# A change to a kernel

A Trainium2 kernel in Tile for eight cores. Each change is traced through the code before it is run; then its result is given, and at the end why.

## The inputs

From the reference program:

~~~python
kernel_name = 'mk_prb_d2_jaxref_r8_9daaf6'
~~~

The reference program's inputs, by name, type and shape, before any split over the cores:

~~~text
L0_attn_encodings: bfloat16 [8, 512, 128]
L0_attn_attn_w: bfloat16 [384, 128]
L0_attn_attn_b: bfloat16 [384]
L0_attn_out_w: bfloat16 [128, 128]
L0_attn_out_b: bfloat16 [128]
L0_ffn_w_fc: bfloat16 [512, 128]
L0_ffn_b_fc: bfloat16 [512]
L0_ffn_w_proj: bfloat16 [128, 512]
L0_ffn_b_proj: bfloat16 [128]
L1_attn_Wq: bfloat16 [128, 128]
L1_attn_Wkv: bfloat16 [256, 128]
L1_attn_Wo: bfloat16 [128, 128]
L1_ffn_Wg: bfloat16 [8, 128, 512]
L1_ffn_Wu: bfloat16 [8, 128, 512]
L1_ffn_Wd: bfloat16 [8, 512, 128]
~~~

## The kernel

This version passes the check below.

~~~python
import ml_dtypes
import numpy as np
import concourse.tile as tile
from concourse import mybir
F32 = mybir.dt.float32
BF16 = mybir.dt.bfloat16
I32 = mybir.dt.int32
AF = mybir.ActivationFunctionType
ALU = mybir.AluOpType
AX = mybir.AxisListType
P = 128
T = 4
H = 16
NE = 8
FT = 4
SCALE = 8.0 ** -0.5
LN_EPS = 1e-5
DEN_EPS = 1e-8
EXP_SET = "natural_log_exp_and_others"
GROUP = [list(range(8))]
MB = 3
def input_shard_spec():
    return {"L0_attn_encodings": (("core_a", "core_b", "hbm"), None, None)}
def _consts():
    ident = np.eye(P, dtype=np.float32)
    p = np.arange(P)
    mask = np.zeros((P, 4, P), np.float32)
    for j in range(4):
        mask[(p // 8) % 4 == j, j, :] = 1.0
    return np.concatenate([ident, mask.reshape(P, 4 * P)], axis=1).astype(ml_dtypes.bfloat16)
def kernel(tc, ins, outs):
    nc = tc.nc
    out = outs[0]
    x_in = ins["L0_attn_encodings"]
    cst_d = nc.inline_tensor(_consts(), name="kconsts")
    import contextlib
    with contextlib.ExitStack() as ctx:
        cp = ctx.enter_context(tc.sbuf_pool(name="cp", bufs=1))
        wk = ctx.enter_context(tc.sbuf_pool(name="wk", bufs=4))
        pp = ctx.enter_context(tc.sbuf_pool(name="pp", bufs=7))
        ps_s = ctx.enter_context(tc.psum_pool(name="ps_s", bufs=2))
        ps_v = ctx.enter_context(tc.psum_pool(name="ps_v", bufs=1))
        ps_m = ctx.enter_context(tc.psum_pool(name="ps_m", bufs=MB))
        ctx.enter_context(tc.manual_schedule())
        def ct(name, shape, dt=BF16):
            return cp.tile(shape, dt, name=name)
        xb = ct("xb", [P, T, P])
        nc.sync.dma_start(out=xb[:], in_=x_in[0].rearrange("(t p) d -> p t d", p=P))
        w0 = ct("w0", [P, 4, P])
        nc.sync.dma_start(out=w0[:, 0:3, :], in_=ins["L0_attn_attn_w"].rearrange("(c p) i -> p c i", p=P))
        cst = ct("cst", [P, 5 * P])
        nc.sync.dma_start(out=cst[:], in_=cst_d[:, :])
        ident = cst[:, 0:P]
        mask3 = cst[:, P:].rearrange("p (j q) -> p j q", j=4)
        brow = ct("brow", [1, 9 * P])
        def row(name):
            return ins[name].rearrange("(o n) -> o n", o=1)
        nc.sync.dma_start(out=brow[:, 0 : 3 * P], in_=row("L0_attn_attn_b"))
        wfc = ct("wfc", [P, T, P])
        nc.sync.dma_start(out=wfc[:], in_=ins["L0_ffn_w_fc"].rearrange("(t p) d -> p t d", p=P))
        nc.sync.dma_start(out=brow[:, 3 * P : 7 * P], in_=row("L0_ffn_b_fc"))
        wpj = ct("wpj", [P, 4 * P])
        nc.sync.dma_start(out=wpj[:], in_=ins["L0_ffn_w_proj"][:, :])
        nc.sync.dma_start(out=w0[:, 3, :], in_=ins["L0_attn_out_w"][:, :])
        nc.sync.dma_start(out=brow[:, 7 * P : 8 * P], in_=row("L0_ffn_b_proj"))
        nc.sync.dma_start(out=brow[:, 8 * P :], in_=row("L0_attn_out_b"))
        w1 = ct("w1", [P, 4, P])
        nc.sync.dma_start(out=w1[:, 0, :], in_=ins["L1_attn_Wq"][:, :])
        nc.sync.dma_start(out=w1[:, 1:3, :], in_=ins["L1_attn_Wkv"].rearrange("(c p) d -> p c d", p=P))
        nc.sync.dma_start(out=w1[:, 3, :], in_=ins["L1_attn_Wo"][:, :])
        wg = ct("wg", [P, NE, FT * P])
        wu = ct("wu", [P, NE, FT * P])
        wd = ct("wd", [P, NE, FT, P])
        nc.sync.dma_start(out=wu[:], in_=ins["L1_ffn_Wu"].rearrange("e d f -> d e f"))
        nc.sync.dma_start(out=wg[:], in_=ins["L1_ffn_Wg"].rearrange("e d f -> d e f"))
        nc.sync.dma_start(out=wd[:], in_=ins["L1_ffn_Wd"].rearrange("e (p c) d -> p e c d", c=FT))
        nc.scalar.preload_act_table_set(EXP_SET)
        epst = ct("epst", [P, 1], F32)
        nc.vector.memset(epst[:], LN_EPS)
        ones = ct("ones", [P, 4 * P])
        nc.vector.memset(ones[:], 1.0)
        one1 = ones[0:1, 0:P]
        held = [0]
        def mtile(name, dt=F32):
            held[0] += 1
            assert held[0] <= MB, name
            return ps_m.tile([P, 512 if dt == F32 else 1024], dt, name=name, tag="m")
        def mfree():
            held[0] -= 1
        def room(k=1):
            return held[0] + k <= MB
        bg = []
        def add(prio, gen):
            bg.append([prio, len(bg), gen])
            bg.sort(key=lambda g: (g[0], g[1]))
        def slot(width=3):
            for g in list(bg[:width]):
                try:
                    next(g[2])
                except StopIteration:
                    bg.remove(g)
        def drain(pred):
            n = 0
            while not pred():
                slot(4)
                n += 1
                assert n < 2000
        done = set()
        def transposes(pt, srcs):
            for i, s in enumerate(srcs):
                nc.tensor.transpose(pt[:, i * P : (i + 1) * P], s, ident)
        def quant_scale(src3, nb, nm):
            am = wk.tile([P, nb], F32, name=f"am_{nm}", tag="am", bufs=4)
            nc.vector.tensor_reduce(am[:], src3, axis=AX.X, op=ALU.max, apply_absolute_value=True)
            yield
            nc.vector.tensor_scalar(am[:], am[:], 2.0**-126, None, op0=ALU.max)
            ai = am[:].bitcast(I32)
            yield
            nc.vector.tensor_scalar(ai, ai, 0x7F800000, None, op0=ALU.bitwise_and)
            yield
            mg = wk.tile([P, nb], F32, name=f"mg_{nm}", tag="mg", bufs=4)
            nc.vector.tensor_scalar(mg[:], am[:], 1.5 * 2.0**20, None, op0=ALU.mult)
            yield
            return mg
        def quant(dst3, src3, nb, nm, e1, e2):
            mg = yield from quant_scale(src3, nb, nm)
            mb = mg[:].unsqueeze(2).broadcast_to([P, nb, 32])
            tmp = wk.tile([P, nb, 32], F32, name=f"qt_{nm}", tag="qt", bufs=4)
            e1.tensor_tensor(tmp[:], src3, mb, op=ALU.add)
            yield
            e2.tensor_tensor(dst3, tmp[:], mb, op=ALU.subtract)
            yield
        def b32(ap):
            return ap.rearrange("p (b k) -> p b k", k=32)
        def flat(t3):
            return t3[:].rearrange("p c d -> p (c d)")
        def bn(src, mv, nm):
            st = wk.tile([P, 6], F32, name=f"st_{nm}", tag="st", bufs=4)
            nc.vector.bn_stats(st[:], src)
            nc.vector.bn_aggr(mv, st[:])
        w0T = ct("w0T", [P, 4, P])
        w1T = ct("w1T", [P, 4, P])
        wTs = [w0T, w1T]
        xnT = [ct(f"xnT{l}", [P, T * P]) for l in range(2)]
        kT = [ct(f"kT{l}", [P, T * P]) for l in range(2)]
        qm = [ct(f"qm{l}", [P, T, 4 * P]) for l in range(2)]
        va = [ct(f"va{l}", [P, T, H * 9]) for l in range(2)]
        for l in range(2):
            nc.gpsimd.memset(va[l][:], 1.0)
        xn = ct("xn", [P, T, P], F32)
        xnb = ct("xnb", [P, T, P])
        xq = ct("xq", [P, T * P])
        xqT = ct("xqT", [P, T * P])
        wfq = ct("wfq", [P, T, P])
        wfT = ct("wfT", [P, T * P])
        wpq = ct("wpq", [P, 4 * P])
        wpT = ct("wpT", [P, 4, P])
        hg = ct("hg", [P, T, 512], F32)
        xres = ct("xres", [P, T, P], F32)
        x1 = ct("x1", [P, T, P], F32)
        y1 = ct("y1", [P, T, P], F32)
        rec = ct("rec", [P, 2, T, H], F32)
        qb = brow[0:1, 0 : 3 * P].rearrange("o (h c d) -> o c h d", h=H, c=3)
        def mm_k(l, t, n):
            pk = mtile(f"pk{l}_{t}")
            sl = slice(t * P, (t + n) * P)
            if l == 0:
                nc.tensor.matmul(pk[:, 0 : n * P], bq2[0:1, P : 2 * P], ones[0:1, 0 : n * P], start=True, stop=False)
            nc.tensor.matmul(pk[:, 0 : n * P], wTs[l][:, 1, :], xnT[l][:, sl], start=l == 1, stop=True)
            return pk
        def mm_q(l, t, n):
            pq = mtile(f"pq{l}_{t}")
            sl = slice(t * P, (t + n) * P)
            if l == 0:
                nc.tensor.matmul(pq[:, 0 : n * P], bq2[0:1, 0:P], ones[0:1, 0 : n * P], start=True, stop=False)
            nc.tensor.matmul(pq[:, 0 : n * P], wTs[l][:, 0, :], xnT[l][:, sl], start=l == 1, stop=True)
            return pq
        def mm_v(l, t, n):
            pv = mtile(f"pvv{l}_{t}")
            for i in range(n):
                o = pv[:, i * P : (i + 1) * P]
                if l == 0:
                    nc.tensor.matmul(o, one1, bq2[0:1, 2 * P :], start=True, stop=False)
                nc.tensor.matmul(o, xnT[l][:, (t + i) * P : (t + i + 1) * P], wTs[l][:, 2, :], start=l == 1, stop=True)
            return pv
        def ev_k(l, t, n, pk, eng):
            dst = kT[l][:, t * P : (t + n) * P]
            eng(dst, pk[:, 0 : n * P])
            mfree()
        def ev_q(l, t, pq, i):
            pqb = pq[:, i * P : (i + 1) * P].unsqueeze(1).broadcast_to([P, 4, P])
            nc.vector.tensor_tensor(qm[l][:, t + i, :].rearrange("p (j q) -> p j q", j=4), pqb, mask3, op=ALU.mult)
        def ev_v(l, t, n, pv, eng):
            o = va[l][:, t : t + n, :].rearrange("p t (h e) -> p (t h) e", e=9)[:, :, 0:8]
            eng(o, pv[:, 0 : n * P].rearrange("p (th e) -> p th e", e=8))
            mfree()
        dve_copy = nc.vector.tensor_copy
        act_copy = nc.scalar.copy
        bq2 = ct("bq2", [1, 3 * P])
        mv0 = ct("mv0", [P, T, 2], F32)
        rs0 = ct("rs0", [P, T], F32)
        nc.gpsimd.tensor_copy(bq2[:].rearrange("o (c h d) -> o c h d", c=3, h=H), qb)
        pw = mtile("pw0", BF16)
        transposes(pw, [w0[:, c, :] for c in range(3)])
        bn(xb[:, 0, :], mv0[:, 0, :], "x0")
        nc.scalar.activation(rs0[:, 0:1], mv0[:, 0:1, 1], AF.Ln, bias=epst[:])
        nc.scalar.activation(rs0[:, 0:1], rs0[:, 0:1], AF.Exp, scale=-0.5)
        for t in range(1, T):
            bn(xb[:, t, :], mv0[:, t, :], f"x{t}")
        nc.scalar.activation(rs0[:, 1:], mv0[:, 1:, 1], AF.Ln, bias=epst[:])
        nc.scalar.activation(rs0[:, 1:], rs0[:, 1:], AF.Exp, scale=-0.5)
        nc.scalar.copy(w0T[:, 0:3, :].rearrange("p c (h d) -> p c h d", h=H), pw[:, 0 : 3 * P].rearrange("p (h c d) -> p c h d", h=H, c=3))
        mfree()
        def ln0(dst, t):
            nc.vector.tensor_scalar(dst[:, t, :], xb[:, t, :], mv0[:, t, 0:1], rs0[:, t : t + 1], op0=ALU.subtract, op1=ALU.mult)
        ln0(xnb, 0)
        px = mtile("px0", BF16)
        transposes(px, [xnb[:, 0, :]])
        act_copy(xnT[0][:, 0:P], px[:, 0:P])
        mfree()
        ln0(xnb, 1)
        q0, k0 = mm_q(0, 0, 1), mm_k(0, 0, 1)
        ev_q(0, 0, q0, 0)
        mfree()
        ev_k(0, 0, 1, k0, act_copy)
        v0 = mm_v(0, 0, 1)
        ev_v(0, 0, 1, v0, act_copy)
        def g_qkv0(t, n):
            for i in range(n):
                if t + i > 1:
                    ln0(xnb, t + i)
            yield
            while not room():
                yield
            px = mtile(f"px{t}", BF16)
            transposes(px, [xnb[:, t + i, :] for i in range(n)])
            yield
            dve_copy(xnT[0][:, t * P : (t + n) * P], px[:, 0 : n * P])
            mfree()
            yield
            while not room(2):
                yield
            pq, pk = mm_q(0, t, n), mm_k(0, t, n)
            yield
            for i in range(n):
                ev_q(0, t, pq, i)
                yield
            mfree()
            ev_k(0, t, n, pk, dve_copy)
            done.add(("qk0", t))
            yield
            while not room():
                yield
            pv = mm_v(0, t, n)
            yield
            ev_v(0, t, n, pv, dve_copy)
            for i in range(n):
                done.add(("qkv0", t + i))
        def g_xq():
            for t in range(T):
                ln0(xn, t)
                yield
            yield from quant(b32(xq[:]), b32(flat(xn)), 16, "xq", nc.vector, nc.vector)
            while not room():
                yield
            px = mtile("pxq", BF16)
            transposes(px, [xq[:, t * P : (t + 1) * P] for t in range(T)])
            yield
            dve_copy(xqT[:], px[:, 0 : 4 * P])
            mfree()
            done.add("xq")
        def g_wf():
            yield from quant(b32(flat(wfq)), b32(flat(wfc)), 16, "wf", nc.gpsimd, nc.gpsimd)
            yield
            while not room():
                yield
            px = mtile("pwf", BF16)
            transposes(px, [wfq[:, c, :] for c in range(4)])
            yield
            dve_copy(wfT[:], px[:, 0 : 4 * P])
            mfree()
            done.add("wf")
        def g_res():
            while not room():
                yield
            pb = mtile("pb")
            nc.tensor.matmul(pb[:, 0:P], one1, brow[0:1, 7 * P : 8 * P], start=True, stop=False)
            nc.tensor.matmul(pb[:, 0:P], one1, brow[0:1, 8 * P :], start=False, stop=True)
            yield
            bbc = ct("bbc", [P, P], F32)
            dve_copy(bbc[:], pb[:, 0:P])
            mfree()
            yield
            for t in range(T):
                nc.gpsimd.tensor_tensor(xres[:, t, :], xb[:, t, :], bbc[:], op=ALU.add)
                yield
            done.add("res")
        def g_wT(src, dst, key):
            while not room():
                yield
            px = mtile(f"p{key}", BF16)
            transposes(px, src)
            yield
            dve_copy(dst, px[:, 0 : len(src) * P])
            mfree()
            done.add(key)
        def g_wp():
            yield from quant(b32(wpq[:]), b32(wpj[:]), 16, "wp", nc.gpsimd, nc.gpsimd)
            yield
            yield from g_wT([wpq[:, c * P : (c + 1) * P] for c in range(4)], flat(wpT), "wp")
        def g_ffn(t):
            hq = wk.tile([P, 512], BF16, name=f"hq{t}", tag="hq")
            yield from quant(b32(hq[:]), b32(hg[:, t, :]), 16, f"h{t}", nc.vector, nc.vector)
            while not (room() and "wp" in done and "res" in done):
                yield
            px = mtile(f"phT{t}", BF16)
            transposes(px, [hq[:, c * P : (c + 1) * P] for c in range(4)])
            yield
            hT = wk.tile([P, 512], BF16, name=f"hT{t}", tag="hT")
            dve_copy(hT[:], px[:, 0 : 4 * P])
            mfree()
            yield
            while not room():
                yield
            pj = mtile(f"pj{t}")
            for c in range(4):
                nc.tensor.matmul(pj[:, 0:P], hT[:, c * P : (c + 1) * P], wpT[:, c, :], start=(c == 0), stop=(c == 3))
            yield
            nc.vector.tensor_tensor(xres[:, t, :], pj[:, 0:P], xres[:, t, :], op=ALU.add)
            mfree()
            done.add(("ffn", t))
        pvt = {}
        def norm(l, t):
            pv = pvt.pop((l, t))
            p9 = pv[:, 0 : H * 9].rearrange("p (h e) -> p h e", e=9)
            rsl = rec[:, l, t, :]
            if l == 1:
                dsl = wk.tile([P, H], F32, name=f"den{t}", tag="den")
                nc.vector.tensor_copy(dsl[:], p9[:, :, 8])
                nc.vector.scalar_tensor_tensor(dsl[:], dsl[:], DEN_EPS, dsl[:], op0=ALU.mult, op1=ALU.add)
                nc.vector.reciprocal(rsl, dsl[:])
            else:
                nc.vector.reciprocal(rsl, p9[:, :, 8])
            o = wk.tile([P, P], BF16, name=f"ao{l}_{t}", tag="ao")
            nc.vector.tensor_tensor(o[:].rearrange("p (h e) -> p h e", e=8), p9[:, :, 0:8], rsl.unsqueeze(2).broadcast_to([P, H, 8]), op=ALU.mult)
            return o
        def g_chain(l, t, o):
            while not room():
                yield
            px = mtile(f"poT{l}{t}", BF16)
            transposes(px, [o[:]])
            yield
            oT = wk.tile([P, P], BF16, name=f"aoT{l}_{t}", tag="aoT")
            dve_copy(oT[:], px[:, 0:P])
            mfree()
            yield
            while not (room() and ("ow" if l == 0 else "w1") in done and (l == 1 or ("ffn", t) in done)):
                yield
            pa = mtile(f"pa{l}{t}")
            nc.tensor.matmul(pa[:, 0:P], oT[:], wTs[l][:, 3, :], start=True, stop=True)
            yield
            if l == 1:
                nc.vector.tensor_tensor(y1[:, t, :], pa[:, 0:P], x1[:, t, :], op=ALU.add)
                mfree()
                done.add(("y1", t))
                return
            nc.vector.tensor_tensor(x1[:, t, :], pa[:, 0:P], xres[:, t, :], op=ALU.add)
            mfree()
            mv = wk.tile([P, 2], F32, name=f"mv1_{t}", tag="mv1")
            bn(x1[:, t, :], mv[:], f"y{t}")
            yield
            rs = wk.tile([P, 1], F32, name=f"rs1_{t}", tag="rs1")
            nc.scalar.activation(rs[:], mv[:, 1:2], AF.Ln, bias=epst[:])
            yield
            nc.scalar.activation(rs[:], rs[:], AF.Exp, scale=-0.5)
            yield
            xn1 = wk.tile([P, P], BF16, name=f"xn1_{t}", tag="xn1")
            nc.vector.tensor_scalar(xn1[:], x1[:, t, :], mv[:, 0:1], rs[:], op0=ALU.subtract, op1=ALU.mult)
            yield
            while not (room() and "w1" in done):
                yield
            px = mtile(f"px1{t}", BF16)
            transposes(px, [xn1[:]])
            yield
            dve_copy(xnT[1][:, t * P : (t + 1) * P], px[:, 0:P])
            mfree()
            done.add(("xn1T", t))
            yield
            while not room(2):
                yield
            pq, pk = mm_q(1, t, 1), mm_k(1, t, 1)
            yield
            ev_q(1, t, pq, 0)
            mfree()
            ev_k(1, t, 1, pk, dve_copy)
            done.add(("qk1", t))
            yield
            while not room():
                yield
            pv = mm_v(1, t, 1)
            yield
            ev_v(1, t, 1, pv, dve_copy)
            done.add(("qkv1", t))
            for u in PRE:
                add(30 + t, g_upre(t, u))
        upre = {}
        PRE = (1, 3)
        def mm_gate(dst, w, e, t):
            we = w[:, e, :].rearrange("p (f c) -> p c f", c=FT)
            xt = xnT[1][:, t * P : (t + 1) * P]
            for c in range(FT):
                nc.tensor.matmul(dst[:, c * P : (c + 1) * P], we[:, c, :], xt, start=True, stop=True)
        def g_upre(t, u):
            up = ct(f"upre{t}_{u}", [P, 2, 512])
            for ii in range(2):
                while not room():
                    yield
                pu = mtile(f"pu{t}_{u}_{ii}")
                mm_gate(pu, wu, 2 * u + ii, t)
                yield
                dve_copy(up[:, ii, :], pu[:])
                mfree()
                yield
            upre[(t, u)] = up
        units = []
        for l in range(2):
            for t in range(T):
                for n, kt in enumerate([t] + list(range(t))):
                    for u in range(2):
                        units.append((l, t, kt, u))
        def qk(unit):
            l, t, kt, u = unit
            drain(lambda: (l, t) == (0, 0) or (f"qk{l}", t) in done or (f"qkv{l}", t) in done)
            sc = ps_s.tile([P, 2, 512], F32, name=f"sc{l}_{t}_{kt}_{u}", tag="sc")
            for ii in range(2):
                r = slice(32 * (2 * u + ii), 32 * (2 * u + ii) + 32)
                nc.tensor.matmul(sc[:, ii, :], kT[l][r, kt * P : (kt + 1) * P], qm[l][r, t, :], start=True, stop=True)
            return sc
        left = {}
        for un in units:
            left[un[:2]] = left.get(un[:2], 0) + 1
        def pv_mm(unit, pe):
            l, t, kt, u = unit
            drain(lambda: (l, t) == (0, 0) or (f"qkv{l}", t) in done)
            first = (l, t) not in pvt
            if first:
                pvt[(l, t)] = ps_v.tile([P, 512], F32, name=f"pv{l}_{t}", tag="pv")
            pv = pvt[(l, t)]
            left[(l, t)] -= 1
            for ii in range(2):
                for j in range(4):
                    h = 4 * (2 * u + ii) + j
                    nc.tensor.matmul(pv[:, h * 9 : h * 9 + 9], pe[:, ii, j * P : (j + 1) * P], va[l][:, kt, h * 9 : h * 9 + 9], start=first, stop=left[(l, t)] == 0 and ii == 1 and j == 3, skip_group_check=True)
                    first = False
            if left[(l, t)] == 0:
                o = norm(l, t)
                add(t if l == 0 else 20 + t, g_chain(l, t, o))
        add(10, g_qkv0(1, 1))
        add(11, g_xq())
        add(12, g_wf())
        add(13, g_qkv0(2, 2))
        add(14, g_wT([w0[:, 3, :]], w0T[:, 3, :], "ow"))
        add(15, g_wp())
        add(15, g_res())
        add(16, g_wT([w1[:, c, :] for c in range(4)], flat(w1T), "w1"))
        def gelu_phase():
            drain(lambda: "xq" in done and "wf" in done and held[0] == 0)
            for t in range(T):
                pf = ps_m.tile([P, 512], F32, name=f"pf{t}", tag="m")
                nc.tensor.matmul(pf[:], one1, brow[0:1, 3 * P : 7 * P], start=True, stop=False)
                nc.tensor.matmul(pf[:], xqT[:, t * P : (t + 1) * P], wfT[:], start=False, stop=True)
                nc.scalar.activation(hg[:, t, :], pf[:], AF.Gelu)
                add(17, g_ffn(t))
            nc.scalar.preload_act_table_set(EXP_SET)
        pend = []
        nxt = qk(units[0])
        for n, un in enumerate(units):
            if un == (0, 2, 2, 0):
                gelu_phase()
            sc = nxt
            if n + 1 < len(units):
                nxt = qk(units[n + 1])
            l, t, kt, u = un
            pe = pp.tile([P, 2, 512], BF16, name=f"pe{l}_{t}_{kt}_{u}", tag="pe")
            nc.scalar.activation(pe[:], sc[:], AF.Exp, scale=SCALE)
            age = 1
            if kt == t:
                pe3 = pe[:].rearrange("p a (j q) -> p (a j) q", q=P)
                nc.gpsimd.affine_select(pe3, pe3, pattern=[[0, 8], [1, P]], compare_op=ALU.is_ge, fill=0.0, base=0, channel_multiplier=-1)
                age = 3
            slot()
            pend.append((n + age, un, pe))
            for p in [p for p in pend if p[0] <= n]:
                pend.remove(p)
                pv_mm(p[1], p[2])
            slot()
        every = [ct(f"ev{t}", [P, 8, P]) for t in range(T)]
        outv = out.rearrange("r (t p) d -> t p r d", p=P)
        munits = [(t, u) for t in range(T) for u in range(NE // 2)]
        def gate(unit):
            t, u = unit
            drain(lambda: ("xn1T", t) in done)
            gp = ps_s.tile([P, 2, 512], F32, name=f"gp{t}_{u}", tag="sc")
            for ii in range(2):
                mm_gate(gp[:, ii, :], wg, 2 * u + ii, t)
            return gp
        pys = {}
        def down(unit, hh):
            t, u = unit
            if t not in pys:
                pys[t] = ps_v.tile([P, 512], F32, name=f"py{t}", tag="pv")
            py = pys[t]
            for ii in range(2):
                e = 2 * u + ii
                for c in range(FT):
                    nc.tensor.matmul(py[:, 0:P], hh[:, ii, c * P : (c + 1) * P], wd[:, e, c, :], start=(e == 0 and c == 0), stop=(e == NE - 1 and c == FT - 1))
            if u == NE // 2 - 1:
                drain(lambda: ("y1", t) in done)
                ob = wk.tile([P, P], BF16, name=f"ob{t}", tag="ob", bufs=4)
                nc.vector.tensor_tensor(ob[:], py[:, 0:P], y1[:, t, :], op=ALU.add)
                with tc.collective(replica_groups=GROUP, shared_outs=[every[t][:]], sems=1) as cc:
                    (recv,) = cc.sems
                    cc.remote_dma_broadcast_einops(every[t][:], ob[:], remote_sem=recv, repeat="R p f -> S p R f")
                    cc.wait_inc(recv, 16, acquire=[every[t][:]])
                nc.sync.dma_start(out=outv[t], in_=every[t][:])
        for p in list(pend):
            slot()
            pv_mm(p[1], p[2])
        nxt = gate(munits[0])
        prev = None
        for n, un in enumerate(munits):
            t, u = un
            gp = nxt
            sg = wk.tile([P, 2, 512], BF16, name=f"sg{t}_{u}", tag="sg", bufs=3)
            nc.scalar.activation(sg[:], gp[:], AF.Silu)
            if n + 1 < len(munits):
                nxt = gate(munits[n + 1])
            slot()
            hh = wk.tile([P, 2, 512], BF16, name=f"hh{t}_{u}", tag="hh", bufs=3)
            if u in PRE:
                drain(lambda: (t, u) in upre)
                nc.vector.tensor_tensor(flat(hh), flat(sg), flat(upre[(t, u)]), op=ALU.mult)
            else:
                for ii in range(2):
                    drain(lambda: room())
                    up = mtile(f"up{t}_{u}_{ii}")
                    mm_gate(up, wu, 2 * u + ii, t)
                    nc.vector.tensor_tensor(hh[:, ii, :], sg[:, ii, :], up[:], op=ALU.mult)
                    mfree()
            if prev is not None:
                down(*prev)
            slot()
            prev = (un, hh)
        down(*prev)
        assert not bg, bg
~~~

## The check

Each version is built for the chip and then run in the instruction-level simulator with its race detector on. The run must end, and the outputs must be finite and agree with the reference within bounds. A version can fail by a data race, a semaphore race, a deadlock, NaN or inf, wrong values, a read of memory that it has not written, or a refusal by the build. The simulator fills memory that was never written with NaN and refuses most reads of bytes that still belong to an earlier tile. Tile gives a tile its slot at its first write; tiles of one tag take their slots in the order in which the code first writes them, while other ready work may be reordered; a deadlock over slots is found when the kernel is built.

## Change 1, to the kernel above

~~~diff
--- before.py
+++ after.py
@@ -41,7 +41,6 @@
         ps_s = ctx.enter_context(tc.psum_pool(name="ps_s", bufs=2))
         ps_v = ctx.enter_context(tc.psum_pool(name="ps_v", bufs=1))
         ps_m = ctx.enter_context(tc.psum_pool(name="ps_m", bufs=MB))
-        ctx.enter_context(tc.manual_schedule())
         def ct(name, shape, dt=BF16):
             return cp.tile(shape, dt, name=name)
         xb = ct("xb", [P, T, P])
@@ -80,31 +79,18 @@
         ones = ct("ones", [P, 4 * P])
         nc.vector.memset(ones[:], 1.0)
         one1 = ones[0:1, 0:P]
-        held = [0]
         def mtile(name, dt=F32):
-            held[0] += 1
-            assert held[0] <= MB, name
             return ps_m.tile([P, 512 if dt == F32 else 1024], dt, name=name, tag="m")
         def mfree():
-            held[0] -= 1
+            pass
         def room(k=1):
-            return held[0] + k <= MB
-        bg = []
-        def add(prio, gen):
-            bg.append([prio, len(bg), gen])
-            bg.sort(key=lambda g: (g[0], g[1]))
-        def slot(width=3):
-            for g in list(bg[:width]):
-                try:
-                    next(g[2])
-                except StopIteration:
-                    bg.remove(g)
-        def drain(pred):
-            n = 0
-            while not pred():
-                slot(4)
-                n += 1
-                assert n < 2000
+            return True
+        def run(gen):
+            for _ in gen:
+                pass
+        def after(inst, *before):
+            for o in before:
+                tc.add_manual_dep(inst.ins, o.ins.name, mybir.DependencyInfo(mybir.DependencyClass.NoSync, mybir.DependencyReason.DATA), reason="order")
         done = set()
         def transposes(pt, srcs):
             for i, s in enumerate(srcs):
@@ -230,16 +216,12 @@
                 if t + i > 1:
                     ln0(xnb, t + i)
             yield
-            while not room():
-                yield
             px = mtile(f"px{t}", BF16)
             transposes(px, [xnb[:, t + i, :] for i in range(n)])
             yield
             dve_copy(xnT[0][:, t * P : (t + n) * P], px[:, 0 : n * P])
             mfree()
             yield
-            while not room(2):
-                yield
             pq, pk = mm_q(0, t, n), mm_k(0, t, n)
             yield
             for i in range(n):
@@ -249,8 +231,6 @@
             ev_k(0, t, n, pk, dve_copy)
             done.add(("qk0", t))
             yield
-            while not room():
-                yield
             pv = mm_v(0, t, n)
             yield
             ev_v(0, t, n, pv, dve_copy)
@@ -261,8 +241,6 @@
                 ln0(xn, t)
                 yield
             yield from quant(b32(xq[:]), b32(flat(xn)), 16, "xq", nc.vector, nc.vector)
-            while not room():
-                yield
             px = mtile("pxq", BF16)
             transposes(px, [xq[:, t * P : (t + 1) * P] for t in range(T)])
             yield
@@ -272,8 +250,6 @@
         def g_wf():
             yield from quant(b32(flat(wfq)), b32(flat(wfc)), 16, "wf", nc.gpsimd, nc.gpsimd)
             yield
-            while not room():
-                yield
             px = mtile("pwf", BF16)
             transposes(px, [wfq[:, c, :] for c in range(4)])
             yield
@@ -281,8 +257,6 @@
             mfree()
             done.add("wf")
         def g_res():
-            while not room():
-                yield
             pb = mtile("pb")
             nc.tensor.matmul(pb[:, 0:P], one1, brow[0:1, 7 * P : 8 * P], start=True, stop=False)
             nc.tensor.matmul(pb[:, 0:P], one1, brow[0:1, 8 * P :], start=False, stop=True)
@@ -296,8 +270,6 @@
                 yield
             done.add("res")
         def g_wT(src, dst, key):
-            while not room():
-                yield
             px = mtile(f"p{key}", BF16)
             transposes(px, src)
             yield
@@ -311,8 +283,6 @@
         def g_ffn(t):
             hq = wk.tile([P, 512], BF16, name=f"hq{t}", tag="hq")
             yield from quant(b32(hq[:]), b32(hg[:, t, :]), 16, f"h{t}", nc.vector, nc.vector)
-            while not (room() and "wp" in done and "res" in done):
-                yield
             px = mtile(f"phT{t}", BF16)
             transposes(px, [hq[:, c * P : (c + 1) * P] for c in range(4)])
             yield
@@ -320,8 +290,6 @@
             dve_copy(hT[:], px[:, 0 : 4 * P])
             mfree()
             yield
-            while not room():
-                yield
             pj = mtile(f"pj{t}")
             for c in range(4):
                 nc.tensor.matmul(pj[:, 0:P], hT[:, c * P : (c + 1) * P], wpT[:, c, :], start=(c == 0), stop=(c == 3))
@@ -345,8 +313,6 @@
             nc.vector.tensor_tensor(o[:].rearrange("p (h e) -> p h e", e=8), p9[:, :, 0:8], rsl.unsqueeze(2).broadcast_to([P, H, 8]), op=ALU.mult)
             return o
         def g_chain(l, t, o):
-            while not room():
-                yield
             px = mtile(f"poT{l}{t}", BF16)
             transposes(px, [o[:]])
             yield
@@ -354,8 +320,6 @@
             dve_copy(oT[:], px[:, 0:P])
             mfree()
             yield
-            while not (room() and ("ow" if l == 0 else "w1") in done and (l == 1 or ("ffn", t) in done)):
-                yield
             pa = mtile(f"pa{l}{t}")
             nc.tensor.matmul(pa[:, 0:P], oT[:], wTs[l][:, 3, :], start=True, stop=True)
             yield
@@ -377,8 +341,6 @@
             xn1 = wk.tile([P, P], BF16, name=f"xn1_{t}", tag="xn1")
             nc.vector.tensor_scalar(xn1[:], x1[:, t, :], mv[:, 0:1], rs[:], op0=ALU.subtract, op1=ALU.mult)
             yield
-            while not (room() and "w1" in done):
-                yield
             px = mtile(f"px1{t}", BF16)
             transposes(px, [xn1[:]])
             yield
@@ -386,8 +348,6 @@
             mfree()
             done.add(("xn1T", t))
             yield
-            while not room(2):
-                yield
             pq, pk = mm_q(1, t, 1), mm_k(1, t, 1)
             yield
             ev_q(1, t, pq, 0)
@@ -395,14 +355,10 @@
             ev_k(1, t, 1, pk, dve_copy)
             done.add(("qk1", t))
             yield
-            while not room():
-                yield
             pv = mm_v(1, t, 1)
             yield
             ev_v(1, t, 1, pv, dve_copy)
             done.add(("qkv1", t))
-            for u in PRE:
-                add(30 + t, g_upre(t, u))
         upre = {}
         PRE = (1, 3)
         def mm_gate(dst, w, e, t):
@@ -413,8 +369,6 @@
         def g_upre(t, u):
             up = ct(f"upre{t}_{u}", [P, 2, 512])
             for ii in range(2):
-                while not room():
-                    yield
                 pu = mtile(f"pu{t}_{u}_{ii}")
                 mm_gate(pu, wu, 2 * u + ii, t)
                 yield
@@ -430,7 +384,6 @@
                         units.append((l, t, kt, u))
         def qk(unit):
             l, t, kt, u = unit
-            drain(lambda: (l, t) == (0, 0) or (f"qk{l}", t) in done or (f"qkv{l}", t) in done)
             sc = ps_s.tile([P, 2, 512], F32, name=f"sc{l}_{t}_{kt}_{u}", tag="sc")
             for ii in range(2):
                 r = slice(32 * (2 * u + ii), 32 * (2 * u + ii) + 32)
@@ -441,7 +394,6 @@
             left[un[:2]] = left.get(un[:2], 0) + 1
         def pv_mm(unit, pe):
             l, t, kt, u = unit
-            drain(lambda: (l, t) == (0, 0) or (f"qkv{l}", t) in done)
             first = (l, t) not in pvt
             if first:
                 pvt[(l, t)] = ps_v.tile([P, 512], F32, name=f"pv{l}_{t}", tag="pv")
@@ -454,52 +406,72 @@
                     first = False
             if left[(l, t)] == 0:
                 o = norm(l, t)
-                add(t if l == 0 else 20 + t, g_chain(l, t, o))
-        add(10, g_qkv0(1, 1))
-        add(11, g_xq())
-        add(12, g_wf())
-        add(13, g_qkv0(2, 2))
-        add(14, g_wT([w0[:, 3, :]], w0T[:, 3, :], "ow"))
-        add(15, g_wp())
-        add(15, g_res())
-        add(16, g_wT([w1[:, c, :] for c in range(4)], flat(w1T), "w1"))
+                ready[(l, t)] = o
+                flush()
+        run(g_qkv0(1, 1))
+        run(g_xq())
+        run(g_wf())
+        run(g_qkv0(2, 1))
         def gelu_phase():
-            drain(lambda: "xq" in done and "wf" in done and held[0] == 0)
+            gl = []
             for t in range(T):
-                pf = ps_m.tile([P, 512], F32, name=f"pf{t}", tag="m")
+                pf = mtile(f"pf{t}")
                 nc.tensor.matmul(pf[:], one1, brow[0:1, 3 * P : 7 * P], start=True, stop=False)
                 nc.tensor.matmul(pf[:], xqT[:, t * P : (t + 1) * P], wfT[:], start=False, stop=True)
-                nc.scalar.activation(hg[:, t, :], pf[:], AF.Gelu)
-                add(17, g_ffn(t))
-            nc.scalar.preload_act_table_set(EXP_SET)
+                gl.append(nc.scalar.activation(hg[:, t, :], pf[:], AF.Gelu))
+                after(gl[-1], gl[-2] if t else last_act[0])
+            pre = nc.scalar.preload_act_table_set(EXP_SET)
+            after(pre, gl[-1])
+            phase[0] = pre
+        hooks = {
+            6: [gelu_phase, g_wT([w0[:, 3, :]], w0T[:, 3, :], "ow"), g_res(), g_wp(), g_wT([w1[:, c, :] for c in range(4)], flat(w1T), "w1"), g_ffn(0)],
+            7: [g_qkv0(3, 1)],
+            9: [g_ffn(1)],
+            12: [g_ffn(2)],
+            15: [g_ffn(3)],
+            24: [g_upre(0, PRE[0])],
+            25: [g_upre(0, PRE[1])],
+            28: [g_upre(1, PRE[0])],
+            29: [g_upre(1, PRE[1])],
+            33: [g_upre(2, PRE[0])],
+            34: [g_upre(2, PRE[1])],
+            36: [g_upre(3, PRE[0])],
+            37: [g_upre(3, PRE[1])],
+        }
+        phase, last_act = [None], [None]
+        ready = {}
+        def flush():
+            for key in sorted(ready):
+                if key[0] == 1 or ("ffn", key[1]) in done:
+                    run(g_chain(*key, ready.pop(key)))
         pend = []
         nxt = qk(units[0])
         for n, un in enumerate(units):
-            if un == (0, 2, 2, 0):
-                gelu_phase()
+            for hk in hooks.get(n, []):
+                if callable(hk):
+                    hk()
+                else:
+                    run(hk)
+            flush()
             sc = nxt
             if n + 1 < len(units):
                 nxt = qk(units[n + 1])
             l, t, kt, u = un
             pe = pp.tile([P, 2, 512], BF16, name=f"pe{l}_{t}_{kt}_{u}", tag="pe")
-            nc.scalar.activation(pe[:], sc[:], AF.Exp, scale=SCALE)
-            age = 1
+            last_act[0] = nc.scalar.activation(pe[:], sc[:], AF.Exp, scale=SCALE)
+            if phase[0] is not None:
+                after(last_act[0], phase[0])
             if kt == t:
                 pe3 = pe[:].rearrange("p a (j q) -> p (a j) q", q=P)
                 nc.gpsimd.affine_select(pe3, pe3, pattern=[[0, 8], [1, P]], compare_op=ALU.is_ge, fill=0.0, base=0, channel_multiplier=-1)
-                age = 3
-            slot()
-            pend.append((n + age, un, pe))
-            for p in [p for p in pend if p[0] <= n]:
-                pend.remove(p)
-                pv_mm(p[1], p[2])
-            slot()
+            for p in pend:
+                pv_mm(*p)
+            pend = [(un, pe)]
         every = [ct(f"ev{t}", [P, 8, P]) for t in range(T)]
         outv = out.rearrange("r (t p) d -> t p r d", p=P)
         munits = [(t, u) for t in range(T) for u in range(NE // 2)]
         def gate(unit):
             t, u = unit
-            drain(lambda: ("xn1T", t) in done)
             gp = ps_s.tile([P, 2, 512], F32, name=f"gp{t}_{u}", tag="sc")
             for ii in range(2):
                 mm_gate(gp[:, ii, :], wg, 2 * u + ii, t)
@@ -515,7 +487,6 @@
                 for c in range(FT):
                     nc.tensor.matmul(py[:, 0:P], hh[:, ii, c * P : (c + 1) * P], wd[:, e, c, :], start=(e == 0 and c == 0), stop=(e == NE - 1 and c == FT - 1))
             if u == NE // 2 - 1:
-                drain(lambda: ("y1", t) in done)
                 ob = wk.tile([P, P], BF16, name=f"ob{t}", tag="ob", bufs=4)
                 nc.vector.tensor_tensor(ob[:], py[:, 0:P], y1[:, t, :], op=ALU.add)
                 with tc.collective(replica_groups=GROUP, shared_outs=[every[t][:]], sems=1) as cc:
@@ -523,33 +494,28 @@
                     cc.remote_dma_broadcast_einops(every[t][:], ob[:], remote_sem=recv, repeat="R p f -> S p R f")
                     cc.wait_inc(recv, 16, acquire=[every[t][:]])
                 nc.sync.dma_start(out=outv[t], in_=every[t][:])
-        for p in list(pend):
-            slot()
-            pv_mm(p[1], p[2])
+        for p in pend:
+            pv_mm(*p)
         nxt = gate(munits[0])
         prev = None
         for n, un in enumerate(munits):
             t, u = un
             gp = nxt
             sg = wk.tile([P, 2, 512], BF16, name=f"sg{t}_{u}", tag="sg", bufs=3)
-            nc.scalar.activation(sg[:], gp[:], AF.Silu)
+            sl = nc.scalar.activation(sg[:], gp[:], AF.Silu)
+            after(sl, last_act[0])
             if n + 1 < len(munits):
                 nxt = gate(munits[n + 1])
-            slot()
             hh = wk.tile([P, 2, 512], BF16, name=f"hh{t}_{u}", tag="hh", bufs=3)
             if u in PRE:
-                drain(lambda: (t, u) in upre)
                 nc.vector.tensor_tensor(flat(hh), flat(sg), flat(upre[(t, u)]), op=ALU.mult)
             else:
                 for ii in range(2):
-                    drain(lambda: room())
                     up = mtile(f"up{t}_{u}_{ii}")
                     mm_gate(up, wu, 2 * u + ii, t)
                     nc.vector.tensor_tensor(hh[:, ii, :], sg[:, ii, :], up[:], op=ALU.mult)
                     mfree()
             if prev is not None:
                 down(*prev)
-            slot()
             prev = (un, hh)
         down(*prev)
-        assert not bg, bg
~~~

### Trace

1. Hunks in order.
 - `tc.manual_schedule()` goes, so ready work may be reordered.
 - `held`, `bg`, `add`, `slot` and `drain` go; `mfree` and `room` become inert; `run` and `after` appear.
 - The `room` waits leave every generator (tag "m", 3 banks), as do the `done` waits in `g_ffn` and `g_chain`. `g_chain` no longer queues `g_upre`.
 - `qk` and `pv_mm` lose their drains; `pv_mm` stores `ready[(l, t)]` and calls `flush`.
 - `g_qkv0(2, 2)` splits into `(2, 1)` and `(3, 1)`.
 - `gelu_phase` uses `mtile` and gets NoSync edges; a `hooks` table places the rest.
 - `pend` now holds one unit, so tag "pe" has fewer live tiles.
 - `gate`, `down` and the expert loop lose drains and slots; Silu gets an edge.

2. Names. Do any calls to `add`, `slot`, `drain`, `bg` or `held` survive? Every such line in the generators, in `qk`, `pv_mm`, `gate`, `down` and in both loops is a minus line. `ready`, `phase` and `last_act` are assigned after `pv_mm` and `gelu_phase` are defined, but before the first call of either. Entries of `hooks` are generators, which are not callable, or `gelu_phase`, so `callable(hk)` separates them. Generator bodies run only in `run`.

3. Unit numbers. Layer 0: t=0 is 0-1, t=1 is 2-5, t=2 is 6-11, t=3 is 12-19. Layer 1: 20-21, 22-25, 26-31, 32-39. Trip n traces `qk(units[n+1])`, the exp of unit n, and `pv_mm` of unit n-1.

4. Layer 0 producers. `qk(units[2])` is traced at n=1, after `run(g_qkv0(1, 1))`. `qk(units[6])` at n=5 follows `g_qkv0(2, 1)`. `qk(units[12])` at n=11 follows hook 7, `g_qkv0(3, 1)`. With n=1, `g_qkv0` calls `ln0(xnb, 3)` for t=3 because `t + i > 1`. All four column blocks of `kT[0]`, `qm[0]` and `va[0]` are therefore written in trace order before their reads.

5. FFN and chains. Is a result read before its producer is traced, now that `done` waits are gone?
 - Hook 6 order: gelu, "ow", res, wp, "w1", ffn(0). `hg`, `wpT`, `xres`, `w0T[:, 3]` and `w1T` exist before `g_ffn(0)` ends. `xqT` and `wfT` come from the `run` calls before the loop.
 - `norm(0, 0)` is at n=2. `flush` holds it, since `("ffn", 0)` is not done, and the flush at n=6 runs the chain.
 - `norm(0, 1)` is at n=6; ffn(1) and the chain are at n=9.
 - `norm(0, 2)` is at n=12, after hook 12, so its own flush runs the chain.
 - `norm(0, 3)` is at n=20, with ffn(3) done at 15.
 Closed by `if key[0] == 1 or ("ffn", key[1]) in done`.

6. Layer 1 reads. `qk(units[20])` at n=19 needs chain 0 (n=6). `qk(units[22])` at 21 needs chain 1 (n=9). `qk(units[26])` at 25 needs chain 2 (n=12). `qk(units[32])` at 31 needs chain 3 (n=20). `g_upre(3, ...)` at 36 and 37 reads `xnT[1]` columns from n=20. All eight `(t, u)` keys for u in (1, 3) appear in hooks 24 to 37, before the expert loop. `y1` for t=3 is written in the final `for p in pend`, ahead of `gate(munits[0])`.

7. `flush` pops from `ready` while iterating. `sorted(ready)` makes a list first, and `g_chain` never touches `ready`. Closed.

8. Slots in trace order.
 - Tag "m", 3 slots: the most at once is pq and pk, two; `ev_q` and `ev_k` are traced before `mm_v`. Each pf is read by its gelu before the next.
 - Tag "sc", 2 slots of two banks: unit n and n+1; the exp of n is traced before `qk(n+2)`. The gates follow the same pattern.
 - Tag "pv", 1 slot: `norm` reads it in the same call as the last matmul; the next (l, t) starts later. `py` ends with `ob` before the next t.
 - Tag "ao", 4 slots: at n=6, the flush frees o(0,0) before `norm(0, 1)` makes the next.
 - "hh" and "sg", 3 slots each: at most two and one live in trace order. "pe", 7 slots: two live.
 Banks are 4+1+3 = 8, unchanged.

9. Can reordering deadlock these slots? First writes of one tag keep code order, and step 8 shows the code order itself fits. The earliest untraced-order instruction still pending has all its predecessors finished, hence a free slot. The new edges must also point backward: gelu 0 to exp of unit 5, each gelu to the one before, preload to gelu 3, exps from unit 6 on to the preload, Silu to the last exp. `last_act[0]` is set by n=6. No edge points forward, so no cycle. The argument order in `after`, dependent first and earlier name second, agrees with an edge that runs from the later instruction to the earlier one.

10. PSUM accumulation under reordering. In `pv_mm` only the first matmul of a (l, t) has `start=True`; the 15 other heads rely on cleared bits in other columns. The Trainium skill's PSUM page says a first matmul clears the bits of the whole bank over its quadrants, so if a head 8 matmul passed the head 0 start, that head's partial sum would be lost. Does anything keep them in order? Dependencies inside one PSUM tensor are kept by bank, not by bytes, and a pair on TensorE gets queue order. All these writes are in one bank of one tile, so the start stays first. The skill's TensorE page says MATMULs start and complete in program order, so queue order suffices where no differing row tiles share a bank. These use K=128, the full rows. This is the riskiest place of the change.

11. Row tiles in `qk`: K=32 slices start at rows 0/32 or 64/96, and `sc[:, ii, :]` puts each in its own bank. The slot's next user waits for the exp that reads it. No two row tiles meet in a bank.

12. Table sets. Layer 0 chain Ln and Exp carry no edge against the Gelu run, so one may fall between Gelus, or after a Silu. The skill's ScalarE page says the compiler puts a load before every activation that needs one; the preload then only affects time. Whether the preload returns an object with `.ins` is not printed; `after(pre, gl[-1])` needs it. That remains a small build risk.

13. Split of `g_qkv0(2, 2)`: `pq2` and `pq3` are now one block each, slices `0:P`, and bias `ones[0:1, 0:P]` matches. Values are unchanged.

14. In-place `affine_select` on `pe`: `pv_mm` used to wait three trips on the diagonal, now one. That age was pacing; the matmul reads `pe` after a tracked gpsimd write, so it waits for it. Likewise `va` memset before `ev_v`, and `xres` gpsimd add before the vector add, share tiles and are tracked.

15. Collectives. The block is unchanged, with `every[t]` distinct per t, and `cc.wait_inc(recv, 16, acquire=...)` before the store of the same tile. `ob` has four slots for four t, so no broadcast source is reused. All cores trace the same program. How the block's ready signals move under free scheduling is not printed.

16. Weighing. Every read has a producer earlier in trace order, slot use fits in trace order, and the edges go backward. The riskiest access is the single-start accumulation in tag "pv", closed by bank-level ordering within `pvt[(l, t)]`. Leftover doubts are the preload's return value and the collective under free scheduling. The version is expected to pass.

Verdict before the run: it passes the check (chance of passing: 79 in 100).

### Result

The version passed the check.

## Why change 1 passed

A near version read memory that it had not written, or went out of bounds:

~~~text
concourse.bass_interp.WorkerFailure: Worker process crashed during simulation: 1 (exit code 1), 2 (exit code 1), 3 (exit code 1), 4 (exit code 1), 5 (exit code 1), 6 (exit code 1), 7 (exit code 1), 8 (exit code 1)
Worker 1 raised RuntimeError: Attempt to read data for sbuf tensor w0T_143 (id: 18) accessed memory that's uninitialized
(The other workers' errors are in this exception's `raised`, and on stderr.)
~~~

From that version to this one:

~~~diff
--- before.py
+++ after.py
@@ -407,5 +407,6 @@
             if left[(l, t)] == 0:
                 o = norm(l, t)
-                run(g_chain(l, t, o))
+                ready[(l, t)] = o
+                flush()
         run(g_qkv0(1, 1))
         run(g_xq())
@@ -424,7 +425,7 @@
             phase[0] = pre
         hooks = {
-            6: [gelu_phase, g_wT([w0[:, 3, :]], w0T[:, 3, :], "ow"), g_res(), g_wp(), g_ffn(0)],
+            6: [gelu_phase, g_wT([w0[:, 3, :]], w0T[:, 3, :], "ow"), g_res(), g_wp(), g_wT([w1[:, c, :] for c in range(4)], flat(w1T), "w1"), g_ffn(0)],
             7: [g_qkv0(3, 1)],
-            9: [g_ffn(1), g_wT([w1[:, c, :] for c in range(4)], flat(w1T), "w1")],
+            9: [g_ffn(1)],
             12: [g_ffn(2)],
             15: [g_ffn(3)],
@@ -439,4 +440,9 @@
         }
         phase, last_act = [None], [None]
+        ready = {}
+        def flush():
+            for key in sorted(ready):
+                if key[0] == 1 or ("ffn", key[1]) in done:
+                    run(g_chain(*key, ready.pop(key)))
         pend = []
         nxt = qk(units[0])
@@ -447,4 +453,5 @@
                 else:
                     run(hk)
+            flush()
             sc = nxt
             if n + 1 < len(units):
~~~

The riskiest place is the layer 0 tail of `g_chain`. It reads `w0T[:, 3, :]`, then `xres`, then `w1T`. The original kernel made it wait with `("ow" if l == 0 else "w1") in done`, `("ffn", t) in done` and `"w1" in done`; this change removes those waits.

The rule comes from the code and the message. Tile orders a read after the writes already traced, so a read traced ahead of its only writer gets nothing.

In the near version `run(g_chain(l, t, o))` ran inside `pv_mm` at n=2, when unit 1 closed (0, 0). The only writer of `w0T[:, 3, :]` is the "ow" generator in hook 6. The message names `w0T`. Its blocks 0 to 2 are written before any trip, so the read is that of block 3, by the `pa` matmul on `wTs[l][:, 3, :]`.

Here `ready[(l, t)] = o` parks the tile, and `if key[0] == 1 or ("ffn", key[1]) in done` holds chain 0 until the `flush()` after hook 6. That hook traces "ow", `g_res` and `g_ffn(0)`. Moving the `w1T` generator from hook 9 to hook 6 matters as well: left at 9, chain 0 at n=6 would read `w1T` unwritten in `mm_q(1, 0, 1)` (not run). The test names only `ffn`, so "ow" and "w1" rest on their place in hook 6, which is traced whole before the `flush()` that runs chain 0.

On a chip. No chip run of this version is shown, and a pass in the simulator leaves that open.

The trace in hindsight. The forecast was right. Step 5 decided it: chains run at n=6, 9, 12 and 20, each after its ffn, and these recount correctly.

Step 12 is false in "or after a Silu". Each layer 0 chain's Ln and Exp feed layer 1 score exps, "pe" slot order puts those no later than the exp of unit 39, and `after(sl, last_act[0])` puts every Silu behind that exp. Falling between Gelus does remain possible.

The result settles step 12's doubt whether the preload returns something with `.ins`, and, for the simulator, step 15's open question about ready signals under free scheduling. Both rested on unprinted builder behaviour.

To carry over. When generator waits on `done` are replaced by a fixed trace order, list every tile the generator reads and check that each writer is traced before the read, including tiles such as `w0T` and `w1T` that the remaining test does not name.
